# A change to a kernel

A Trainium2 kernel in raw Bass. Each change is traced through the code before it is run; then its result is given, and at the end why.

## The inputs

From the reference program:

~~~python
kernel_name = 'mk_perceiver_d2_seqx_r4_e5e5e0'
~~~

The reference program's inputs, by name, type and shape:

~~~text
x: float32 [32, 64, 256]
ctx_512: float32 [32, 256, 128]
L0_xattn_Wq: float32 [256, 256]
L0_xattn_Wkv: float32 [512, 128]
L0_xattn_Wo: float32 [256, 256]
L0_attn_w_attn: float32 [256, 768]
L0_attn_b_attn: float32 [768]
L0_attn_w_proj: float32 [256, 256]
L0_attn_b_proj: float32 [256]
L0_ffn_w_gate: float32 [1024, 256]
L0_ffn_w_up: float32 [1024, 256]
L0_ffn_w_down: float32 [256, 1024]
L1_xattn_Wq: float32 [256, 256]
L1_xattn_bq: float32 [256]
L1_xattn_Wk: float32 [128, 256]
L1_xattn_bk: float32 [256]
L1_xattn_Wv: float32 [128, 256]
L1_xattn_bv: float32 [256]
L1_attn_W: float32 [768, 256]
L1_attn_b: float32 [768]
L1_ffn_gate_w: float32 [32, 256]
L1_ffn_gate_bias: float32 [32]
L1_ffn_expert_gate: float32 [32, 128, 256]
L1_ffn_expert_up: float32 [32, 128, 256]
L1_ffn_expert_down: float32 [32, 256, 128]
L1_ffn_shared_gate: float32 [256, 256]
L1_ffn_shared_up: float32 [256, 256]
L1_ffn_shared_down: float32 [256, 256]
~~~

## The kernel

This version passes the check below. Parts that the changes do not touch are left out, as marked.

~~~python
import concourse.bass as bass
from concourse import mybir
from contextlib import ExitStack
F32 = mybir.dt.float32
F32R = mybir.dt.float32r
BF16 = mybir.dt.bfloat16
ALU = mybir.AluOpType
ACT = mybir.ActivationFunctionType
AX = mybir.AxisListType
P = 128
BATCH, SEQ, DIM = 32, 64, 256
CTX, CDIM = 256, 128
HEADS = 16
HD = DIM // HEADS
TOK = BATCH * SEQ
NPAIR = TOK // P
HALF = 2
# ... lines 18 to 22 left out
SCALE = float(HD) ** -0.5
NEG = -1e30
GIVEN = {}
def given(s):
    return GIVEN.get(s.name, 0)
# ... lines 28 to 37 left out
def pipeline(eng, body, once=None):
# ... lines 39 to 62 left out
def build(nc, io, out, stages=6):
    with ExitStack() as ctx:
        def sb(name, shape, dt=F32):
            return ctx.enter_context(nc.sbuf_tensor(name, list(shape), dt))
        credits = {"tensor": [], "vector": [], "scalar": [], "gpsimd": []}
        def sem(name, credit=0, by=None):
            s = ctx.enter_context(nc.semaphore(name))
            if credit:
                GIVEN[s.name] = credit
                credits[by].append(s)
            return s
        ps = ctx.enter_context(nc.psum_tensor("ps", [P, 8, 512], F32))
        X = sb("X", [P, NPAIR, DIM])
        ident = sb("ident", [P, P])
        headmask = sb("headmask", [P, 8])
        oddmask = sb("oddmask", [P, 2])
        causal = sb("causal", [P, SEQ])
# ... lines 80 to 87 left out
        hT = sb("hT", [P, 2, HALF, P])
# ... lines 89 to 97 left out
        s_half = sem("s_half")
# ... lines 99 to 118 left out
        const_loads = [
            (ident, io["c_ident"]), (wq1, cin(io["wq1"])), (headmask, io["c_headmask"]),
            (wkv1, io["wkv1"]), (oddmask, io["c_oddmask"]), (wo1, cin(io["wo1"])), (ones, io["c_ones"]),
        ]
        late_loads = [
            (causal, io["c_causal"]),
# ... lines 125 to 133 left out
        def ln_dve(eng, n, i, u, between=None):
# ... lines 135 to 146 left out
            eng.nop(nofuse=True)
            eng.bn_aggr(lnmv[:, u, :], lnstat[:, u, :]).then_inc(ln_mv, 1)
        def ln_dve2(eng, n, i, u, reader=None, _=0):
# ... lines 150 to 153 left out
            eng.tensor_scalar(h[:, u, :], X[:, i, :], lnmv[:, u, 0:1], lnrs[:, u, :],
                              ALU.subtract, ALU.mult).then_inc(ln_h, 1)
        def ln_pool(eng, n, i, u):
            b = NPAIR * n
            eng.wait_ge(ln_mv, b + i + 1)
            eng.tensor_tensor(lneps[:, u, :], lnmv[:, u, 1:2], epsc[:, :], ALU.add).then_inc(ln_eps, 1)
            eng.wait_ge(ln_eps, b + i + 1)
            eng.tensor_tensor(lnrs[:, u, :], lneps[:, u, :], mhalf[:, :], ALU.pow).then_inc(ln_rs, 1)
        def transpose2(eng, dst, src):
            for c in range(HALF):
                ins = eng.transpose(dst[:, c * P:(c + 1) * P], src[:, c * P:(c + 1) * P], ident[:, :])
            return ins
        def ln_pe(eng, n, i, u, bank):
            eng.wait_ge(ln_h, NPAIR * n + i + 1)
            transpose2(eng, ps[:, bank, :], h[:, u, :]).then_inc(ln_T, 1)
        def ln_act(eng, n, i, u, bank, readers=None):
            eng.wait_ge(ln_T, given(ln_T) + lnt[n] + i + 1)
# ... lines 171 to 177 stand in the diff
                xin = io["x"].rearrange("(n p) d -> p n d", p=P)
                sp.dma_start(X[:, 0:2, :], xin[:, 0:2, :]).then_inc(s_x0, 16)
                for dst, src in const_loads:
                    sp.dma_start(dst[:], src).then_inc(s_const, 16)
            @block.vector
            def _(eng):
# ... lines 184 to 189 stand in the diff
            credits[name].clear()
        env = dict(locals())
        number = [0]
        def local(*layers):
            with ExitStack() as stack:
# ... lines 195 to 197 left out
                for layer, *args in layers:
                    layer(nc, ctx, env, *args)
# ... lines 200 to 218 left out
def cross_heads(nc, ctx, env):
    g = env
    sb, sem, ps, X, io = g["sb"], g["sem"], g["ps"], g["X"], g["io"]
    ident, headmask, oddmask, hT = g["ident"], g["headmask"], g["oddmask"], g["hT"]
# ... lines 223 to 225 left out
    wq, wkv, wo = g["wq1"], g["wkv1"], g["wo1"]
# ... lines 227 to 230 left out
    Qs = sb("Qs", [P, 2, HALF, P])
    Qh = sb("Qh", [P, 2, HALF, P], F32R); Ql = sb("Ql", [P, HALF, P])
    Qbh = sb("Qbh", [P, 2, HALF, 2, 8 * SEQ], F32R)
    Qbl = sb("Qbl", [P, 2, HALF, 2, 8 * SEQ], F32R)
    KTh = sb("KTh", [P, 2, HALF, 2 * CTX], F32R); KTl = sb("KTl", [P, 2, HALF, 2 * CTX], F32R)
    V = sb("V", [P, 2, 4, DIM])
    Pr = sb("Pr", [P, 4, 2, CTX])
    PT = sb("PT", [P, 2, 2, 2, P])
    mx = sb("mx", [P, 3, 2])
    den = sb("den", [P, 2, 2, HALF, 4])
    rden = sb("rden", [P, HALF, 4, 2])
    Oe = sb("Oe", [P, 2 * HALF, SEQ])
    OT = sb("OT", [P, 2, 2 * HALF, SEQ])
    On = sb("On", [P, 2, DIM])
    OnT = sb("OnT", [P, 2, HALF, P])
# ... lines 246 to 248 left out
    absw = sb("absw3", [P, 2 * INNER]); part = sb("part3", [P, 3])
    wq3, wsc, wrs, ones = g["wq3"], g["wsc"], g["wrs"], g["ones"]
    SB = [0, 1, 2, 0, 1, 2, 0, 1]
    TB = [3, 4]
    OB = 5
# ... lines 254 to 267 left out
    s_const, s_half, s_w1, s_x = g["s_const"], g["s_half"], g["s_w1"], g["s_x"]
    all_consts = 16 * len(g["const_loads"])
    order = [(half, b, s) for half in range(HALF) for b in range(2) for s in range(2)]
    with nc.Block() as block:
# ... lines 272 to 290 left out
        def _(eng):
            g["give"](eng, "tensor")
            eng.wait_ge(s_const, all_consts)
            def scores(i, u, k):
                half, b, s = order[k]
                if k % 4 == 0:
                    eng.wait_ge(c_qbd, given(c_qbd) + 8 * i + 4 * half + 4)
                    eng.wait_ge(c_ke, 2 * i + half + 1)
                eng.wait_ge(c_exp, given(c_exp) + prev_use(SB, i, k))
                for pl in range(2):
                    p = 2 * s + pl
                    out = ps[:, SB[k], pl * CTX:(pl + 1) * CTX]
                    qh, ql = (q[:, u, half, b, p * P:(p + 1) * P] for q in (Qbh, Qbl))
                    kh, kl = (q[:, u, half, b * CTX:(b + 1) * CTX] for q in (KTh, KTl))
# ... lines 305 to 308 left out
            def turn(i, u, k):
                eng.wait_ge(c_exp, given(c_exp) + NS * i + k + 1)
                eng.wait_ge(c_te, given(c_te) + NS * i + k - 1)
                for pl in range(2):
                    for kt in range(2):
                        ins = eng.transpose(ps[:, TB[k % 2], (2 * pl + kt) * P:(2 * pl + kt + 1) * P],
                                            Pr[:, k % 4, pl, kt * P:(kt + 1) * P], ident[:, :])
                ins.then_inc(c_t, 1)
            def pv(i, u, k):
                half, b, s = order[k]
# ... lines 319 to 322 left out
                r = 2 * half + b
                for pl in range(2):
                    p = 2 * s + pl
                    for kt in range(2):
                        ins = eng.matmul(ps[32 * p:32 * p + 32, OB, r * P:(r + 1) * P],
                                         V[:, u, 2 * b + kt, half * P + 32 * p:half * P + 32 * p + 32],
                                         PT[:, k % 2, pl, kt, :], start=(kt == 0), stop=(kt == 1),
                                         tile_position=(0, 32 * p))
                ins.then_inc(c_pv, 1)
            def qproj(i, u):
                eng.wait_ge(ln_hT, i + 1)
                for m in range(HALF):
# ... lines 335 to 338 left out
            def kproj(i, u, m, ld):
# ... lines 340 to 347 left out
                out, w = ps[:, (FA, FB)[m], :], slice(m * P, (m + 1) * P)
# ... lines 349 to 351 left out
            def vproj(i, u, m):
# ... lines 353 to 356 left out
                for t in range(2):
                    out, c = ps[:, FA, t * DIM:(t + 1) * DIM], slice((2 * m + t) * P, (2 * m + t + 1) * P)
# ... lines 359 to 368 left out
            def tail2(t, u):
                eng.wait_ge(c_on, t + 1)
                transpose2(eng, ps[:, FB, :], On[:, u, :]).then_inc(c_t2, 1)
            def tail3(t, u):
                eng.wait_ge(c_t2e, given(c_t2e) + t + 1)
                for c in range(HALF):
                    ins = eng.matmul(ps[:, FB, 0:DIM], OnT[:, u, c, :], wo[:, c, :],
                                     start=(c == 0), stop=(c == 1))
                ins.then_inc(c_wo, 1)
            def body(i, u, front, mid, tail, ld):
                v = 1 - u
                def step(k):
# ... lines 381 to 386 left out
                    if mid and k >= 3:
                        pv(i, u, k - 3)
                    elif tail and k < 3:
                        pv(i - 1, v, NS - 3 + k)
# ... lines 391 to 417 left out
            def weight_sums():
                eng.wait_ge(q_part, 3)
                eng.wait_ge(c_ke, 4)
                eng.matmul(ps[:, FB, 0:3], ones[:, :], part[:, :], start=True, stop=True).then_inc(q_sum, 1)
# ... lines 422 to 424 left out
        def _(eng):
            g["give"](eng, "vector")
            def rowmax(i, k):
                eng.wait_ge(c_s, given(c_s) + NS * i + k + 1)
                eng.tensor_reduce(mx[:, SB[k], :], ps[:, SB[k], :].rearrange("p (a n) -> p a n", a=2),
                                  AX.X, ALU.max, negate=True).then_inc(c_max, 1)
            def turned(i, k):
                eng.wait_ge(c_t, given(c_t) + NS * i + k + 1)
                eng.wait_ge(c_pv, given(c_pv) + NS * i + k - 1)
                eng.tensor_copy(PT[:, k % 2, :, :, :], ps[:, TB[k % 2], :]).then_inc(c_te, 1)
# ... lines 435 to 438 left out
            def o_out(i, u):
                eng.wait_ge(c_pv, given(c_pv) + NS * i + NS)
                eng.wait_ge(c_t1, given(c_t1) + i - 1)
                O = ps[:, OB, :].rearrange("p (r e q) -> p r e q", r=2 * HALF, e=2)
                eng.tensor_scalar(Oe[:, :, :], O[:, :, 0, :], oddmask[:, 0:1], None,
                                  ALU.mult).then_inc(c_o1, 1)
                eng.wait_ge(c_o1, i + 1)
                eng.scalar_tensor_tensor(out=OT[:, u, :, :], in0=O[:, :, 1, :], scalar=oddmask[:, 1:2],
                                         in1=Oe[:, :, :], op0=ALU.mult, op1=ALU.add).then_inc(c_o2, 1)
            def denominators(t, u):
                eng.wait_ge(c_exp, given(c_exp) + NS * (t + 1))
                for b in range(2):
                    for e in range(2):
                        eng.reciprocal(rden[64 * b:64 * b + 64, :, :, e],
                                       den[64 * e:64 * e + 64, u, b, :, :]).then_inc(c_rd, 1)
            def normalise(t, u):
# ... lines 455 to 457 left out
                eng.tensor_tensor(On[:, u, :].rearrange("p (h d) -> p h d", d=HD),
                                  ps[:, FB, 0:DIM].rearrange("p (h d) -> p h d", d=HD),
                                  rden[:, :, :, :].rearrange("p a b c -> p (a b c)").unsqueeze(2)
                                  .to_broadcast([P, HEADS, HD]), ALU.mult).then_inc(c_on, 1)
            def add_x(t):
                eng.wait_ge(c_wo, given(c_wo) + t + 1)
                eng.tensor_tensor(X[:, t, :], ps[:, FB, 0:DIM], X[:, t, :], ALU.add).then_inc(s_xdone, 1)
            def quantise(t):
                at = bass.ds(QW * t, QW) if not isinstance(t, int) else slice(QW * t, QW * (t + 1))
# ... lines 467 to 472 left out
                eng.nop(nofuse=True)
                for n in range(3):
                    eng.tensor_scalar(rounded[:, n, :], flat[n][:, at], wrs[:, n:n + 1], ROUND, ALU.mult,
                                      ALU.add).then_inc(q_r, 1)
# ... lines 477 to 521 left out
            def weight_scales():
                eng.wait_ge(q_sum, 1)
                eng.tensor_scalar(wsc[:, :], ps[:, FB, 0:3], 1.0 / (DIM * INNER), 1e-5, ALU.mult,
                                  ALU.max).then_inc(q_sc, 1)
                eng.wait_ge(q_sc, 1)
                eng.reciprocal(wrs[:, :], wsc[:, :]).then_inc(q_rs, 1)
# ... lines 528 to 530 left out
            for n in (2, 5):
                eng.tensor_scalar(g["bqs"][n][:, :], g["bqk"][n][:, 0:2], SCALE, None, ALU.mult)
            eng.tensor_copy(g["identb"][:, :], ident[:, :])
        @block.scalar
        def _(eng):
            g["give"](eng, "scalar")
            def exps(i, u, k):
                half, b, s = order[k]
                eng.wait_ge(c_max, NS * i + k + 1)
                eng.wait_ge(c_t, given(c_t) + NS * i + k - 3)
                if k == 0:
                    eng.wait_ge(c_rd, given(c_rd) + 4 * (i - 1))
                for pl in range(2):
                    ins = eng.activation(Pr[:, k % 4, pl, :], ps[:, SB[k], pl * CTX:(pl + 1) * CTX], ACT.Exp,
                                         bias=mx[:, SB[k], pl:pl + 1],
                                         accum_out=den[:, u, b, half, 2 * s + pl:2 * s + pl + 1])
                ins.then_inc(c_exp, 1)
            def q_out(i, u):
# ... lines 549 to 551 left out
                eng.activation(Qs[:, u, :, :], ps[:, FA, 0:DIM], ACT.Copy, scale=SCALE).then_inc(c_qe, 1)
# ... lines 553 to 560 left out
            def v_out(i, u, m):
                eng.wait_ge(c_v, given(c_v) + 2 * i + m + 1)
                eng.wait_ge(c_pv, given(c_pv) + NS * (i - 1))
                eng.activation(V[:, u, 2 * m:2 * m + 2, :], ps[:, FA, :],
# ... lines 565 to 569 left out
            def weight_part(n):
# ... lines 571 to 573 left out
                eng.activation(absw[:, :], raw3[n][:, :, :].rearrange("p c n -> p (c n)"), ACT.Abs,
                               accum_out=part[:, n:n + 1]).then_inc(q_part, 1)
            def body(i, u, front, mid, tail, ld):
                v = 1 - u
                def ex(*ks):
                    if mid:
                        for k in ks:
                            exps(i, u, k)
# ... lines 582 to 615 left out
        def _(eng):
            g["give"](eng, "gpsimd")
            eng.wait_ge(s_half, 2)
# ... lines 619 to 625 left out
            def spread(i, u):
                eng.wait_ge(c_qe, i + 1)
                eng.wait_ge(c_qbd, given(c_qbd) + 8 * i)
                eng.tensor_tensor(Ql[:, :, :], Qs[:, u, :, :], Qh[:, u, :, :].bitcast(F32),
# ... lines 630 to 632 left out
                for half in range(HALF):
                    for src, dst in ((Qh[:, u, :, :].bitcast(F32), Qbh), (Ql[:, :, :], Qbl)):
                        for b in range(2):
                            eng.tensor_tensor(
                                dst[:, u, half, b, :].rearrange("p (j q) -> p j q", q=SEQ),
                                src[:, half, b * SEQ:(b + 1) * SEQ].unsqueeze(1).to_broadcast([P, 8, SEQ]),
                                headmask[:, :].unsqueeze(2).to_broadcast([P, 8, SEQ]),
                                ALU.mult).then_inc(c_qbd, 1)
# ... lines 641 to 648 left out
def self_heads(nc, ctx, env, layer):
    g = env
    sb, sem, ps, X = g["sb"], g["sem"], g["ps"], g["X"]
    ident, headmask, causal, hT = g["ident"], g["headmask"], g["causal"], g["hT"]
# ... lines 653 to 655 left out
    w, bqk, bv = g["wqkv"][layer], g["bqk"][layer], g["bv"][layer]
    proj = layer == 2
    bqs = g["bqs"][layer]
    wproj, bproj = g["wproj"], g["bproj"]
    L = layer - 1
    base = NPAIR * L
# ... lines 662 to 674 stand in the diff
    xb = sb("xb", [P, 2, DIM])
    x_st, x_mv, x_eps, x_rs, x_mean = (g["x_" + k] for k in ("st", "mv", "eps", "rs", "mean"))
# ... lines 677 to 686 stand in the diff
        else:
            GIVEN[g["a_" + name].name] = credit + per_pair[name] * NPAIR
        return g["a_" + name]
# ... lines 690 to 698 stand in the diff
        @block.tensor
        def _(eng):
            g["give"](eng, "tensor")
            def scores(i, u, k):
                if k == 0:
                    eng.wait_ge(a_qe, given(a_qe) + 2 * i + 2)
# ... lines 705 to 729 stand in the diff
                eng.wait_ge(a_qe, given(a_qe) + 2 * i)
                for m in (2, 3, 0, 1):
                    for c in range(2):
                        ins = eng.matmul(ps[:, FQ, m * P:(m + 1) * P], w[:, c, m * P:(m + 1) * P],
                                         hT[:, u, c, :], start=(c == 0), stop=(c == 1))
                ins.then_inc(a_qk, 1)
            def vproj(i, u):
                eng.wait_ge(a_ve, given(a_ve) + 4 * i)
                for c in range(2):
                    ins = eng.matmul(ps[:, FA, DIM:2 * DIM], hT[:, u, c, :], w[:, c, 2 * DIM:3 * DIM],
# ... lines 740 to 746 stand in the diff
                eng.wait_ge(s_xdone, given(s_xdone) + base + t)
                for c in range(HALF):
                    ins = eng.matmul(ps[:, FB, DIM:2 * DIM], OnT[:, u, c, :], wproj[:, c, :],
                                     start=(c == 0), stop=(c == 1))
                ins.then_inc(a_wo, 1)
            def body(i, u, front, mid, tail, late, ld):
# ... lines 753 to 759 left out
                if tail:
                    pv(i - 1, v, 1)
# ... lines 762 to 770 left out
                if mid:
                    pv(i, u, 0)
                if tail and proj:
                    tail3(i - 1, v)
            long_pipeline(eng, body)
        @block.vector
        def _(eng):
# ... lines 778 to 787 stand in the diff
                eng.wait_ge(a_v, given(a_v) + i + 1)
                eng.wait_ge(a_pv, given(a_pv) + 2 * (i - 1))
                for b in range(2):
                    r = slice(SEQ * b, SEQ * (b + 1))
                    for e in range(2):
                        eng.tensor_tensor(
                            V[SEQ * e:SEQ * (e + 1), u, :, b, HD * e:HD * (e + 1)],
                            ps[r, FA, DIM:2 * DIM].rearrange("p (n e d) -> p n e d", e=2, d=HD)[:, :, e, :],
# ... lines 796 to 817 stand in the diff
                    eng.wait_ge(a_xb, given(a_xb) + t + 1)
# ... lines 819 to 825 stand in the diff
                eng.nop(nofuse=True)
                eng.bn_stats(nst[:, u, :], X[:, t, :]).then_inc(x_st, 1)
            def next_mean(t, u):
                eng.wait_ge(x_st, t + 1)
                eng.wait_ge(x_rs, given(x_rs) + t - 1)
                eng.nop(nofuse=True)
# ... lines 832 to 858 left out
                    next_keep(i - 2, u)
                if front:
                    v_out(i + 1, v)
            long_pipeline(eng, body)
# ... lines 863 to 879 stand in the diff
                eng.activation(PT[:, k, :, :], ps[:, TB[k], :], ACT.Copy).then_inc(a_te, 1)
            def qk_out(i, u):
                eng.wait_ge(a_qk, given(a_qk) + i + 1)
                eng.wait_ge(a_kbd, given(a_kbd) + 4 * (i - 1))
                for m in range(2):
                    eng.activation(KT[:, u, m, :], ps[:, FQ, (2 + m) * P:(3 + m) * P], ACT.Identity,
                                   bias=bqk[:, 2 + m:3 + m]).then_inc(a_ke, 1)
                eng.wait_ge(a_s, given(a_s) + 2 * (i - 1))
                for m in range(2):
                    eng.activation(Qs[:, u, m, :], ps[:, FQ, m * P:(m + 1) * P], ACT.Identity,
                                   bias=bqs[:, m:m + 1], scale=SCALE).then_inc(a_qe, 1)
# ... lines 891 to 894 left out
            def body(i, u, front, mid, tail, late, ld):
                v = 1 - u
                if tail:
                    turned(i - 1, 1)
                if front:
                    if not known(i, 1):
# ... lines 901 to 929 stand in the diff
                eng.tensor_tensor(neps[:, u, :], nmv[:, u, 1:2], g["epsc"][:, :], ALU.add).then_inc(x_eps, 1)
                eng.wait_ge(x_eps, t + 1)
                eng.tensor_tensor(g["rs6"][:, bass.ds(t, 1)], neps[:, u, :], g["mhalf"][:, :],
                                  ALU.pow).then_inc(x_rs, 1)
            def body(i, u, front, mid, tail, late, ld):
                v = 1 - u
                if front and not opening(i):
                    ln_pool(eng, L, i + 1, v)
                elif closing(i) and proj:
# ... lines 939 to 950 stand in the diff
def quantised_ffn(nc, ctx, env):
    g = env
    sb, sem, ps, X = g["sb"], g["sem"], g["ps"], g["X"]
    ln_dve, ln_dve2, ln_pool = g["ln_dve"], g["ln_dve2"], g["ln_pool"]
# ... lines 955 to 961 left out
    r = sb("r3", [P, 2, DIM]); xq = sb("xq3", [P, 2, DIM], BF16); xqT = sb("xqT3", [P, 2, HALF, P], BF16)
# ... lines 963 to 965 left out
    GB, UB = [0, 2], [1, 3]
    XT, AT, OB = 4, 5, 6
# ... lines 968 to 974 left out
    with nc.Block() as block:
        @block.tensor
        def _(eng):
            g["give"](eng, "tensor")
            def xt(i, u):
# ... lines 980 to 983 left out
                for c in range(HALF):
                    ins = eng.transpose(out[:, c * P:(c + 1) * P], xq[:, u, c * P:(c + 1) * P], identb[:, :])
                ins.then_inc(f_xt, 1)
            def gu(i, u):
                eng.wait_ge(f_xte, i + 1)
                for q in range(2):
                    eng.wait_ge(f_sg, given(f_sg) + 2 * (i - 1) + q + 1)
                    for c in range(HALF):
# ... lines 992 to 995 left out
                    for c in range(HALF):
# ... lines 997 to 1006 left out
            def down(t, u):
                eng.wait_ge(f_ate, given(f_ate) + t + 1)
                eng.wait_ge(s_xdone, given(s_xdone) + base + t)
                for c in range(8):
                    ins = eng.matmul(ps[:, OB, 0:DIM], aqT[:, u, c, :], wd[:, c, :], start=(c == 0), stop=(c == 7))
# ... lines 1012 to 1024 left out
        def _(eng):
# ... lines 1026 to 1028 left out
            def front1(i, u):
# ... lines 1030 to 1033 left out
                eng.tensor_scalar(ac[:, u, :], am[:, u, :], 1e-5, 1.0 / 127.0, ALU.max, ALU.mult).then_inc(f_ac, 1)
                eng.wait_ge(f_ac, i + 1)
                eng.reciprocal(sc[:, u, :], ac[:, u, :]).then_inc(f_sc, 1)
                eng.wait_ge(f_sg, given(f_sg) + 2 * (i - 1))
                eng.tensor_scalar(dq[:, u, :], wsc[:, :], ac[:, u, :], None, ALU.mult).then_inc(f_dq, 1)
            def mul(i, u, q):
# ... lines 1040 to 1043 left out
                eng.scalar_tensor_tensor(out=a[:, u, q * 512:(q + 1) * 512], in0=ps[:, UB[q], :],
                                         scalar=dq[:, u, 1:2], in1=sg[:, u, q * 512:(q + 1) * 512],
                                         op0=ALU.mult, op1=ALU.mult).then_inc(f_a, 1)
            def amax2(i, u):
# ... lines 1048 to 1051 left out
                eng.tensor_scalar(ac2[:, u, :], am2[:, u, :], 1e-5, 1.0 / 127.0, ALU.max, ALU.mult).then_inc(f_ac2, 1)
                eng.wait_ge(f_ac2, i + 1)
                eng.reciprocal(sc2[:, u, :], ac2[:, u, :]).then_inc(f_sc2, 1)
                eng.tensor_scalar(dq2[:, u, :], wsc[:, 2:3], ac2[:, u, :], None, ALU.mult).then_inc(f_dq2, 1)
            def add_x(t, u):
                eng.wait_ge(f_o, given(f_o) + t + 1)
                eng.wait_ge(f_dq2, t + 1)
                eng.scalar_tensor_tensor(out=X[:, t, :], in0=ps[:, OB, 0:DIM], scalar=dq2[:, u, :],
                                         in1=X[:, t, :], op0=ALU.mult, op1=ALU.add).then_inc(s_xdone, 1)
# ... lines 1061 to 1085 left out
        def _(eng):
# ... lines 1087 to 1094 left out
            def round2(i, u):
                eng.wait_ge(f_sc2, i + 1)
                eng.wait_ge(f_aq, given(f_aq) + i - 1)
                eng.activation(ar[:, u, :], a[:, u, :], ACT.Identity, bias=rnd[:, 0:1],
# ... lines 1099 to 1101 left out
                eng.activation(aq[:, u, :], ar[:, u, :], ACT.Identity, bias=rnd[:, 1:2]).then_inc(f_aq, 1)
# ... lines 1103 to 1125 left out
        def _(eng):
            g["give"](eng, "gpsimd")
            def round1(i, u):
                eng.wait_ge(f_sc, i + 1)
                eng.nop(nofuse=True)
                eng.tensor_scalar(r[:, u, :], h[:, u, :], sc[:, u, :], ROUND, ALU.mult, ALU.add).then_inc(f_r, 1)
                eng.wait_ge(f_r, given(f_r) + i + 1)
                eng.wait_ge(f_xt, given(f_xt) + i - 1)
                eng.nop(nofuse=True)
# ... lines 1135 to 1144 left out
def cross_single(nc, ctx, env):
    g = env
    sb, sem, ps, X, io = g["sb"], g["sem"], g["ps"], g["X"], g["io"]
# ... lines 1148 to 1154 left out
    QT = sb("QT4", [P, 2, HALF, P])
    KT = sb("KT4", [P, 2, HALF, 2 * CTX])
    V = sb("V4", [P, 2, 4, DIM])
    Pr = sb("Pr4", [P, 2, CTX]); PT = sb("PT4", [P, 2, 2, P])
    mx = sb("mx4", [P, 2, 1]); den = sb("den4", [P, 2, 1]); rd = sb("rd4", [P, 2, 1])
    L = 3
    base = NPAIR * L
    SB, TB, LQ, OB = [0, 1], 2, 3, [4, 5]
# ... lines 1163 to 1165 left out
    d_q = sem(n + "q"); d_qe = sem(n + "qe", 3, "scalar"); d_k = sem(n + "k", 3, "tensor"); d_ke = sem(n + "ke", 3, "scalar")
    d_v = sem(n + "v", 3, "tensor"); d_ve = sem(n + "ve", 2, "vector"); d_s = sem(n + "s", 2, "tensor")
    d_max = sem(n + "max"); d_exp = sem(n + "exp", 2, "scalar"); d_t = sem(n + "t", 2, "tensor")
    d_w = sem(n + "w"); d_cxh = sem(n + "cxh"); d_cxl = sem(n + "cxl", 2, "gpsimd")
    d_te = sem(n + "te", 2, "scalar"); d_o = sem(n + "o", 2, "tensor"); d_rd = sem(n + "rd", 2, "vector")
    with nc.Block() as block:
# ... lines 1172 to 1181 left out
        def _(eng):
            g["give"](eng, "tensor")
            def qproj(i, u):
                eng.wait_ge(ln_hT, g["lnt"][L] + i + 1)
                for m in range(HALF):
# ... lines 1187 to 1190 left out
            def kproj(i, u, m, ld):
# ... lines 1192 to 1198 left out
                out, w = ps[:, (FA, FB)[m], :], slice(m * P, (m + 1) * P)
# ... lines 1200 to 1211 left out
            def scores(i, u):
# ... lines 1213 to 1215 left out
                for b in range(2):
                    for c in range(HALF):
                        ins = eng.matmul(ps[64 * b:64 * b + 64, SB[u], 0:CTX], QT[:, u, c, 64 * b:64 * b + 64],
                                         KT[:, u, c, b * CTX:(b + 1) * CTX], start=(c == 0), stop=(c == 1),
                                         tile_position=(0, 64 * b))
# ... lines 1221 to 1228 left out
            def pv(i, u):
# ... lines 1230 to 1232 left out
                for b in range(2):
                    for kt in range(2):
                        ins = eng.matmul(ps[64 * b:64 * b + 64, OB[u], 0:DIM], PT[:, u, kt, 64 * b:64 * b + 64],
                                         V[:, u, 2 * b + kt, :], start=(kt == 0), stop=(kt == 1),
                                         tile_position=(0, 64 * b))
# ... lines 1238 to 1258 left out
        def _(eng):
            g["give"](eng, "vector")
            def rowmax(i, u):
                eng.wait_ge(d_s, given(d_s) + i + 1)
                eng.wait_ge(d_exp, given(d_exp) + i - 1)
                eng.tensor_reduce(mx[:, u, :], ps[:, SB[u], 0:CTX], AX.X, ALU.max, negate=True).then_inc(d_max, 1)
            def v_out(i, u, m):
                eng.wait_ge(d_v, given(d_v) + 2 * i + m + 1)
                eng.wait_ge(d_o, given(d_o) + i - 1)
                eng.tensor_tensor(V[:, u, 2 * m:2 * m + 2, :], ps[:, (FA, FB)[m], :].rearrange("p (t n) -> p t n", t=2),
                                  bv[:, :].unsqueeze(1).to_broadcast([P, 2, DIM]), ALU.add).then_inc(d_ve, 1)
            def add_x(i, u):
                eng.wait_ge(d_exp, given(d_exp) + i + 1)
                eng.reciprocal(rd[:, u, :], den[:, u, :]).then_inc(d_rd, 1)
                eng.wait_ge(d_rd, given(d_rd) + i + 1)
                eng.wait_ge(d_o, given(d_o) + i + 1)
                eng.scalar_tensor_tensor(out=X[:, i, :], in0=ps[:, OB[u], 0:DIM], scalar=rd[:, u, :],
                                         in1=X[:, i, :], op0=ALU.mult, op1=ALU.add).then_inc(s_xdone, 1)
# ... lines 1277 to 1298 left out
        def _(eng):
            g["give"](eng, "scalar")
            def q_out(i, u):
                eng.wait_ge(d_q, i + 1)
                eng.wait_ge(d_s, given(d_s) + i - 1)
                for m in range(HALF):
                    eng.activation(QT[:, u, m, :], ps[:, LQ, m * P:(m + 1) * P], ACT.Identity,
                                   bias=bqk[:, m:m + 1]).then_inc(d_qe, 1)
            def k_out(i, u, m):
                eng.wait_ge(d_k, given(d_k) + 2 * i + m + 1)
                eng.activation(KT[:, u, m, :], ps[:, (FA, FB)[m], :], ACT.Identity,
                               bias=bqk[:, 2 + m:3 + m]).then_inc(d_ke, 1)
# ... lines 1311 to 1314 left out
            def exps(i, u):
                eng.wait_ge(d_max, i + 1)
                eng.wait_ge(d_t, given(d_t) + i - 1)
                eng.wait_ge(d_rd, given(d_rd) + i - 1)
                eng.activation(Pr[:, u, :], ps[:, SB[u], 0:CTX], ACT.Exp, bias=mx[:, u, :],
                               accum_out=den[:, u, :]).then_inc(d_exp, 1)
            def turned(i, u):
                eng.wait_ge(d_t, given(d_t) + i + 1)
                eng.wait_ge(d_o, given(d_o) + i - 1)
                eng.activation(PT[:, u, :, :], ps[:, TB, 0:DIM], ACT.Copy).then_inc(d_te, 1)
# ... lines 1325 to 1367 left out
def router(nc, ctx, env):
    g = env
    sb, sem, ps, X, io = g["sb"], g["sem"], g["ps"], g["X"], g["io"]
# ... lines 1371 to 1391 left out
    before = 5 * NPAIR
# ... lines 1393 to 1440 left out
    def weights_turn(eng, half):
        eng.wait_ge(r_w, half + 1)
# ... lines 1443 to 1447 left out
    def copies_scores(eng):
# ... lines 1449 to 1452 left out
        def scores(half):
            eng.wait_ge(r_lb, half + 1)
            eng.activation(score[:, half * HP:(half + 1) * HP, :].rearrange("p t e -> p (t e)"),
                           ps[:, LB[half], 0:HP * EXPERTS], ACT.Sigmoid).then_inc(r_sc, 1)
# ... lines 1457 to 1467 left out
    def weights_out(eng, half):
        eng.wait_ge(r_t, half + 1)
        eng.activation(WT[:, half * HP * P:(half + 1) * HP * P].rearrange("e (b n) -> e b n", b=2),
                       ps[0:NE, 4:6, :], ACT.Copy).then_inc(r_wt, 1)
    def rows(eng):
        eng.memset(gs[:, :, :], NEG).then_inc(r_c, 1)
        eng.memset(W[:, :, 0:NE - EXPERTS], 1.0).then_inc(r_c, 1)
        with eng.Fori(0, NPAIR // QUAD) as j:
            for q in range(QUAD):
                t = QUAD * j + q
                eng.tensor_scalar(hn[:, t, :], X[:, t, :], mean[:, bass.ds(t, 1)], rs[:, bass.ds(t, 1)],
                                  ALU.subtract, ALU.mult).then_inc(ln_h, 1)
    def routing(eng, half, parts):
# ... lines 1481 to 1485 left out
        if 0 in parts:
            eng.wait_ge(r_sc, half + 1)
# ... lines 1488 to 1514 left out
        if 3 in parts:
# ... lines 1516 to 1521 left out
            eng.tensor_tensor(W[:, T, NE - EXPERTS:NE], msk[:, T, :],
                              tot[:, T, :].to_broadcast([P, HP, EXPERTS]), ALU.mult).then_inc(r_w, 1)
# ... lines 1524 to 1532 left out
    g["route"] = dict(load_first=load_first, transposes_logits=transposes_logits, weights_turn=weights_turn,
                      copies_scores=copies_scores, weights_out=weights_out, low_halves=low_halves, ready=ready,
                      rows=rows, routing=routing, r_wt=r_wt)
def experts(nc, ctx, env):
    g = env
    sb, sem, ps, X, io, out = g["sb"], g["sem"], g["ps"], g["X"], g["io"], g["out"]
# ... lines 1539 to 1547 left out
    GB, UB, OB = [0, 1], [2, 3], [[4, 5], [6, 7]]
# ... lines 1549 to 1560 left out
    def rows(i, n):
# ... lines 1562 to 1571 left out
    with nc.Block() as block:
        @block.sync
        def _(sp):
# ... lines 1575 to 1578 left out
            for s in range(SG):
                def body(e, E, u, ld):
# ... lines 1581 to 1588 left out
                    sp.dma_start(wb[:, u, :], src.to_broadcast([P, 2 * UT])).then_inc(m_wb[u], 16)
# ... lines 1590 to 1665 left out
        def _(eng):
            g["give"](eng, "scalar")
            for s in range(SG):
# ... lines 1669 to 1683 left out
                def body(e, E, u, ld):
# ... lines 1685 to 1696 left out
                    if s and known(e, 2) and e == 1:
                        eng.wait_ge(m_y, 8 * s)
                        eng.dma_start(rows(8 * (s - 1), 8), X[:, 8 * (s - 1):8 * s, :]).then_inc(m_out, 16)
# ... lines 1700 to 1706 left out
                for m in range(2):
                    for tt in range(2):
                        eng.activation(OT[:, 2 * m + tt, :], ps[:, OB[m][tt], :], ACT.Copy).then_inc(m_ot, 1)
        @block.vector
        def _(eng):
            g["give"](eng, "vector")
            for s in range(SG):
# ... lines 1714 to 1721 left out
                def mul(E, tt):
# ... lines 1723 to 1727 left out
                    eng.tensor_tensor(a[:, tt, :], sw[:, tt, :], ps[:, UB[tt], :], ALU.mult).then_inc(m_a, 1)
# ... lines 1729 to 1749 left out
                for q in range(4):
                    eng.wait_ge(m_tt, 4 * s + q + 1)
                    for r in range(2):
                        i = 8 * s + 2 * q + r
                        eng.tensor_tensor(X[:, i, :], ps[:, 4 + q, r * DIM:(r + 1) * DIM], X[:, i, :],
                                          ALU.add).then_inc(m_y, 1)
        @block.gpsimd
        def _(eng):
# ... lines 1758 to 1761 left out
            for s in range(SG):
                def body(e, E, u, ld):
                    if not known(E, 2):
                        eng.wait_ge(m_wb[u], 16 * (ld - 1))
                    for tt in range(2):
                        eng.wait_ge(m_sg, given(m_sg) + 2 * E + tt + 1)
                        eng.wait_ge(m_a, given(m_a) + 2 * (E - 1) + tt + 1)
                        eng.tensor_tensor(sw[:, tt, :], sg[:, tt, :], wb[:, u, tt * UT:(tt + 1) * UT],
                                          ALU.mult).then_inc(m_sw, 1)
                each_expert(eng, s, body)
def layout(inputs):
# ... lines 1773 to 1779 left out
    def part(name, at):
# ... lines 1781 to 1819 left out
~~~

## The check

Each version is built for the chip and then run in the instruction-level simulator with its race detector on. The run must end, and the outputs must be finite and agree with the reference within bounds. A version can fail by a data race, a semaphore race, a deadlock, NaN or inf, wrong values, a read of memory that it has not written, or a refusal by the build. The simulator fills memory that was never written with NaN and refuses most reads of bytes that still belong to an earlier tile. The race detector takes semaphore waits and drains, with what follows from them, as order. Queue order serves between TensorE's matmuls and transposes, except in the row-tile case below; on another engine it does not order a compute instruction's write after an earlier compute instruction's read, whatever the distance. It also counts as data races, when nothing orders them, two engines on one PSUM bank and 32-partition quadrant, reads included; two matmuls from different row tiles of one tiling mode into one bank and quadrant; and two Pool instructions in which different Q7 cores both read or both write the same 16 partitions, the cores being counted from each operand's start partition. A wait on an engine's compute instruction covers its earlier compute instructions. Most reads of SBUF or PSUM bytes last written under another tensor's name are refused, padding included.

## Change 1, to the kernel above

~~~diff
--- before.py
+++ after.py
@@ -171,7 +171,8 @@
             if readers is not None:
                 readers()
             eng.activation(hT[:, u, :, :], ps[:, bank, 0:DIM], ACT.Copy).then_inc(ln_hT, 1)
-        Vs = sb("Vs", [P, 2, HEADS // 2, 2, 2 * HD])
+        Vs = sb("Vs", [P, 2, HEADS // 2, 2, 2 * HD + 2])
+        mask4 = sb("mask4", [P, 4]); s_mask4 = sem("s_mask4")
         with nc.Block() as block:
             @block.sync
             def _(sp):
@@ -184,6 +185,10 @@
                 eng.memset(mhalf[:, :], -0.5).then_inc(s_half, 1)
                 eng.memset(epsc[:, :], EPS).then_inc(s_half, 1)
                 eng.memset(Vs[:, :, :, :, :].rearrange("p u n b c -> p (u n b c)"), 0.0).then_inc(s_half, 1)
+                eng.wait_ge(s_half, 3)
+                for e in range(2):
+                    eng.memset(Vs[SEQ * e:SEQ * (e + 1), :, :, :, 2 * HD + e].rearrange("p u n b -> p (u n b)"),
+                               1.0).then_inc(s_half, 1)
         def give(eng, name):
             for s in credits[name]:
                 eng.sem_inc(s, given(s))
@@ -662,13 +667,13 @@
     HP = HEADS // 4
     Qs = sb("Qs", [P, 2, HALF, P])
     KT = sb("KT", [P, 2, HALF, P])
-    Kbd = sb("Kbd", [P, 2, HALF, 2, 8 * SEQ])
+    Kbd = sb("Kbd", [P, 2, HALF, 2, 4 * SEQ])
+    mask4, s_mask4 = g["mask4"], g["s_mask4"]
     V = g["Vs"]
     Sm = sb("Sm", [P, 2, 8 * SEQ])
     Pr = sb("Pr", [P, 2, 8 * SEQ])
     PT = sb("PT", [P, 2, HP, P])
     mx = sb("mx", [P, 2, 8])
-    den = sb("den", [P, 2, HEADS])
     rden = sb("rden", [P, HEADS])
     On = sb("On", [P, 2, DIM])
     OnT = sb("OnT", [P, 2, HALF, P])
@@ -677,10 +682,10 @@
     nst = sb("nst", [P, 2, 6]); nmv = sb("nmv", [P, 2, 2]); neps = sb("neps", [P, 2, 1])
     SB = [0, 1]
     TB = [2, 3]
-    OB = 4
+    OB, OW = 4, 2 * HD + 2
     FA, FQ, FB = 5, 6, 7
-    per_pair = {"qk": 1, "ke": 2, "qe": 2, "kbd": 4, "v": 1, "ve": 4, "s": 2, "m": 2, "max": 2, "exp": 4, "t": 2,
-                "te": 2, "pv": 2, "rd": 1, "on": 2, "t2": 1, "t2e": 1, "wo": 1, "xb": 1}
+    per_pair = {"qk": 1, "ke": 2, "qe": 2, "kbd": 4, "v": 1, "ve": 4, "s": 2, "m": 2, "max": 2, "sub": 2, "exp": 2, "t": 2,
+                "te": 2, "pv": 2, "rd": 1, "on": 1, "t2": 1, "t2e": 1, "wo": 1, "xb": 1}
     def counter(name, credit=0, by=None):
         if layer == 2:
             g["a_" + name] = sem("a_" + name, credit, by)
@@ -690,9 +695,9 @@
     a_qk = counter("qk"); a_ke = counter("ke"); a_qe = counter("qe"); a_kbd = counter("kbd", 4, "gpsimd")
     a_v = counter("v"); a_ve = counter("ve")
     a_s = counter("s", 2, "tensor"); a_m = counter("m", 2, "vector"); a_max = counter("max")
-    a_exp = counter("exp", 4, "scalar")
+    a_sub = counter("sub"); a_exp = counter("exp", 2, "scalar")
     a_t = counter("t", 2, "tensor"); a_te = counter("te", 2, "scalar"); a_pv = counter("pv", 2, "tensor")
-    a_rd = counter("rd", 1, "vector"); a_on = counter("on")
+    a_rd = counter("rd"); a_on = counter("on")
     a_t2 = counter("t2", 1, "tensor"); a_t2e = counter("t2e", 1, "scalar"); a_wo = counter("wo", 2, "tensor")
     a_xb = counter("xb")
     with nc.Block() as block:
@@ -705,25 +710,29 @@
                 eng.wait_ge(a_kbd, given(a_kbd) + 4 * i + 2 * k + 2)
                 eng.wait_ge(a_m, given(a_m) + 2 * (i - 1) + k + 1)
                 for b in range(2):
-                    ins = eng.matmul(ps[SEQ * b:SEQ * (b + 1), SB[k], :], Qs[:, u, k, SEQ * b:SEQ * (b + 1)],
-                                     Kbd[:, u, k, b, :], start=True, stop=True, tile_position=(0, SEQ * b))
+                    for r in range(2):
+                        rows = slice(64 * r, 64 * r + 64)
+                        ins = eng.matmul(ps[SEQ * b:SEQ * (b + 1), SB[r], 4 * SEQ * k:4 * SEQ * (k + 1)],
+                                         Qs[rows, u, k, SEQ * b:SEQ * (b + 1)], Kbd[rows, u, k, b, :],
+                                         start=True, stop=True, tile_position=(64 * r, SEQ * b))
                 ins.then_inc(a_s, 1)
             def turn(i, u, k):
                 eng.wait_ge(a_te, given(a_te) + 2 * (i - 1) + k + 1)
+                eng.wait_ge(a_exp, given(a_exp) + 2 * i + k + 1)
                 for j in range(HP):
-                    if j % 2 == 0:
-                        eng.wait_ge(a_exp, given(a_exp) + 4 * i + 2 * k + j // 2 + 1)
                     ins = eng.transpose(ps[:, TB[k], j * P:(j + 1) * P], Pr[:, k, j * P:(j + 1) * P], ident[:, :])
                 ins.then_inc(a_t, 1)
             def pv(i, u, k):
                 if k == 0:
-                    eng.wait_ge(a_on, given(a_on) + 2 * i)
+                    eng.wait_ge(a_on, given(a_on) + i)
                     eng.wait_ge(a_ve, given(a_ve) + 4 * i + 4)
                 eng.wait_ge(a_te, given(a_te) + 2 * i + k + 1)
                 for j in range(HP):
                     n = HP * k + j
-                    ins = eng.matmul(ps[:, OB, SEQ * n:SEQ * (n + 1)], PT[:, k, j, :],
-                                     V[:, u, n, :, :].rearrange("p b c -> p (b c)"), start=True, stop=True)
+                    for b in range(2):
+                        q = slice(SEQ * b, SEQ * (b + 1))
+                        ins = eng.matmul(ps[q, OB, OW * n:OW * (n + 1)], PT[:, k, j, q], V[:, u, n, b, :],
+                                         start=True, stop=True, tile_position=(0, SEQ * b))
                 ins.then_inc(a_pv, 1)
             def qkproj(i, u):
                 eng.wait_ge(ln_hT, g["lnt"][L] + i + 1)
@@ -740,7 +749,7 @@
                                      start=(c == 0), stop=(c == 1))
                 ins.then_inc(a_v, 1)
             def tail2(t, u):
-                eng.wait_ge(a_on, given(a_on) + 2 * t + 2)
+                eng.wait_ge(a_on, given(a_on) + t + 1)
                 transpose2(eng, ps[:, FB, :], On[:, u, :]).then_inc(a_t2, 1)
             def tail3(t, u):
                 eng.wait_ge(a_t2e, given(a_t2e) + t + 1)
@@ -778,10 +787,13 @@
             g["give"](eng, "vector")
             def mask(i, k):
                 eng.wait_ge(a_s, given(a_s) + 2 * i + k + 1)
-                eng.wait_ge(a_exp, given(a_exp) + 4 * (i - 1) + 2 * k + 2)
+                eng.wait_ge(a_exp, given(a_exp) + 2 * (i - 1) + k + 1)
                 S = Sm[:, k, :].rearrange("p (h n) -> p h n", n=SEQ)
-                eng.tensor_tensor(S, ps[:, SB[k], :].rearrange("p (h n) -> p h n", n=SEQ),
-                                  causal[:, :].unsqueeze(1).to_broadcast([P, 8, SEQ]), ALU.add).then_inc(a_m, 1)
+                eng.tensor_tensor(Sm[:, k, :].rearrange("p (r h n) -> p r h n", r=2, n=SEQ),
+                                  ps[:, SB[0]:SB[0] + 2, 4 * SEQ * k:4 * SEQ * (k + 1)].rearrange(
+                                      "p r (h n) -> p r h n", n=SEQ),
+                                  causal[:, :].unsqueeze(1).unsqueeze(1).to_broadcast([P, 2, 4, SEQ]),
+                                  ALU.add).then_inc(a_m, 1)
                 eng.wait_ge(a_m, given(a_m) + 2 * i + k + 1)
                 eng.tensor_reduce(mx[:, k, :], S, AX.X, ALU.max, negate=True).then_inc(a_max, 1)
             def v_out(i, u):
@@ -796,22 +808,20 @@
                             bv[r, :].rearrange("p (n e d) -> p n e d", e=2, d=HD)[:, :, e, :],
                             ALU.add).then_inc(a_ve, 1)
             def normalise(t, u):
-                eng.wait_ge(a_exp, given(a_exp) + 4 * t + 4)
-                eng.wait_ge(a_on, given(a_on) + 2 * t)
-                eng.reciprocal(rden[:, :], den[:, u, :]).then_inc(a_rd, 1)
+                eng.wait_ge(a_pv, given(a_pv) + 2 * t + 2)
+                eng.wait_ge(a_on, given(a_on) + t)
+                O = ps[:, OB, 0:8 * OW].rearrange("p (n c) -> p n c", c=OW)
+                eng.reciprocal(rden[:, :].rearrange("p (n e) -> p n e", e=2), O[:, :, 2 * HD:OW]).then_inc(a_rd, 1)
                 eng.wait_ge(a_rd, given(a_rd) + t + 1)
-                eng.wait_ge(a_pv, given(a_pv) + 2 * t + 2)
                 if proj:
                     eng.wait_ge(a_t2, given(a_t2) + t - 1)
                 else:
                     eng.wait_ge(s_xdone, given(s_xdone) + base + t - 1)
-                for b in range(2):
-                    r = slice(SEQ * b, SEQ * (b + 1))
-                    eng.tensor_tensor(
-                        On[r, u, :].rearrange("p (n e d) -> p n e d", e=2, d=HD),
-                        ps[r, OB, :].rearrange("p (n b e d) -> p n b e d", b=2, e=2, d=HD)[:, :, b, :, :],
-                        rden[r, :].rearrange("p (n e) -> p n e", e=2).unsqueeze(3).to_broadcast([SEQ, 8, 2, HD]),
-                        ALU.mult).then_inc(a_on, 1)
+                eng.tensor_tensor(
+                    On[:, u, :].rearrange("p (n e d) -> p n e d", e=2, d=HD),
+                    O[:, :, 0:2 * HD].rearrange("p n (e d) -> p n e d", d=HD),
+                    rden[:, :].rearrange("p (n e) -> p n e", e=2).unsqueeze(3).to_broadcast([P, 8, 2, HD]),
+                    ALU.mult).then_inc(a_on, 1)
             def add_x(t, u):
                 if proj:
                     eng.wait_ge(a_wo, given(a_wo) + t + 1)
@@ -819,7 +829,7 @@
                     eng.tensor_tensor(X[:, t, :], ps[:, FB, DIM:2 * DIM], xb[:, u, :],
                                       ALU.add).then_inc(s_xdone, 1)
                 else:
-                    eng.wait_ge(a_on, given(a_on) + 2 * t + 2)
+                    eng.wait_ge(a_on, given(a_on) + t + 1)
                     eng.tensor_tensor(X[:, t, :], On[:, u, :], X[:, t, :], ALU.add).then_inc(s_xdone, 1)
             def next_stats(t, u):
                 eng.wait_ge(s_xdone, given(s_xdone) + base + t + 1)
@@ -863,17 +873,10 @@
         @block.scalar
         def _(eng):
             g["give"](eng, "scalar")
-            def exps(i, u, k, part):
-                if part == 0:
-                    eng.wait_ge(a_max, given(a_max) + 2 * i + k + 1)
-                    eng.wait_ge(a_t, given(a_t) + 2 * (i - 1) + k + 1)
-                    if k == 0:
-                        eng.wait_ge(a_rd, given(a_rd) + i - 1)
-                for h in range(4 * part, 4 * part + 4):
-                    n = slice(SEQ * h, SEQ * (h + 1))
-                    ins = eng.activation(Pr[:, k, n], Sm[:, k, n], ACT.Exp, bias=mx[:, k, h:h + 1],
-                                         accum_out=den[:, u, 8 * k + h:8 * k + h + 1])
-                ins.then_inc(a_exp, 1)
+            def exps(i, k):
+                eng.wait_ge(a_sub, given(a_sub) + 2 * i + k + 1)
+                eng.wait_ge(a_t, given(a_t) + 2 * (i - 1) + k + 1)
+                eng.activation(Pr[:, k, :], Sm[:, k, :], ACT.Exp).then_inc(a_exp, 1)
             def turned(i, k):
                 eng.wait_ge(a_t, given(a_t) + 2 * i + k + 1)
                 eng.wait_ge(a_pv, given(a_pv) + 2 * (i - 1) + k + 1)
@@ -901,29 +904,35 @@
                         eng.wait_ge(a_v, given(a_v) + i)
                     ln_act(eng, L, i + 1, v, FA)
                 if mid:
-                    exps(i, u, 0, 0)
-                    exps(i, u, 0, 1)
+                    exps(i, 0)
                 if front:
                     qk_out(i + 1, v)
                 if mid:
                     turned(i, 0)
-                    exps(i, u, 1, 0)
                 if tail and proj:
                     ot_out(i - 1, v)
                 if mid:
-                    exps(i, u, 1, 1)
+                    exps(i, 1)
             long_pipeline(eng, body)
         @block.gpsimd
         def _(eng):
             g["give"](eng, "gpsimd")
+            if layer == 2:
+                eng.tensor_tensor(mask4[:, :], headmask[:, 0:4], headmask[:, 4:8], ALU.add).then_inc(s_mask4, 1)
+            eng.wait_ge(s_mask4, 1)
+            def centre(i, k):
+                eng.wait_ge(a_max, given(a_max) + 2 * i + k + 1)
+                S = Sm[:, k, :].rearrange("p (h n) -> p h n", n=SEQ)
+                eng.tensor_tensor(S, S, mx[:, k, :].unsqueeze(2).to_broadcast([P, 8, SEQ]),
+                                  ALU.add).then_inc(a_sub, 1)
             def spread(i, u, half):
                 eng.wait_ge(a_ke, given(a_ke) + 2 * i + half + 1)
                 eng.wait_ge(a_s, given(a_s) + 2 * (i - 1))
                 for b in range(2):
                     eng.tensor_tensor(
                         Kbd[:, u, half, b, :].rearrange("p (j q) -> p j q", q=SEQ),
-                        KT[:, u, half, b * SEQ:(b + 1) * SEQ].unsqueeze(1).to_broadcast([P, 8, SEQ]),
-                        headmask[:, :].unsqueeze(2).to_broadcast([P, 8, SEQ]),
+                        KT[:, u, half, b * SEQ:(b + 1) * SEQ].unsqueeze(1).to_broadcast([P, 4, SEQ]),
+                        mask4[:, :].unsqueeze(2).to_broadcast([P, 4, SEQ]),
                         ALU.mult).then_inc(a_kbd, 1)
             def next_scale(t, u):
                 eng.wait_ge(x_mv, t + 1)
@@ -939,12 +948,15 @@
                     ln_pool(eng, L + 1, 0, v)
                 if mid:
                     spread(i, u, 1)
+                    centre(i, 0)
                 if tail and proj:
                     eng.wait_ge(a_wo, given(a_wo) + i - 2)
                     eng.wait_ge(s_xdone, given(s_xdone) + base + i - 2)
                     eng.tensor_tensor(xb[:, v, :], X[:, i - 1, :], bproj[:, :], ALU.add).then_inc(a_xb, 1)
                 if late and not proj:
                     next_scale(i - 2, u)
+                if mid:
+                    centre(i, 1)
                 if front:
                     spread(i + 1, v, 0)
             long_pipeline(eng, body)
~~~

### Trace

**Step 1, the hunks in order.**
1. `Vs` gets 34 columns per (u, n, b). `mask4` and `s_mask4` are new.
2. The Vector engine zeroes `Vs`, waits `s_half` 3, and writes ones into column 32+e of rows 64e to 64e+63.
3. `Kbd` shrinks to 4*SEQ, and `den` is removed.
4. `OW` = 34. `per_pair` gains sub 2, and exp becomes 2, on 1.
5. Counters: `a_sub` is new, the `a_exp` credit is 2, and `a_rd` has no credit.
6. `scores`: K=64 row tiles write both banks 0 and 1, columns 256k to 256k+255. `turn` has one `a_exp` wait, and `pv` uses column tiles and 34-wide outputs in bank 4.
7. `tail2` waits for one `a_on` per pair.
8. `mask` reads banks 0 and 1 in one instruction.
9. `normalise` takes denominators from bank 4. `add_x` has a new count.
10. Scalar: one `exps` per k.
11. GpSimd: `mask4`, `centre`, and a narrower `spread`. `centre(i, 0)` follows `spread(i, u, 1)`, and `centre(i, 1)` stands before `spread(i + 1, v, 0)`.

**Step 2, ones in Vs.** Are the ones ordered after the zeroes? The three earlier increments give 3, and `eng.wait_ge(s_half, 3)` covers the zero memset. The indexed view has steps 544, 68 and 34, counts 2, 8 and 2, so it merges into one run of 32 elements with step 34. The final count is 5. The printed GpSimd wait is `s_half` 2, still met by the same first two increments. `v_out` writes columns 16e to 16e+15, so columns 32 and 33 survive. Row block e carries the keys of head 2n+e, so column 32+e sums exactly that head's probabilities.

**Step 3, mask4 and Kbd.** A partition of head h in its half has its one in column h mod 4 of `mask4`. Row tile r then holds heads 4r to 4r+3. The result for head 8k+4r+j lands in bank r, column 256k+64j. The rearrangement `p (r h n)` stores it in `Sm[:, k]` at 64(4r+j), the same place as before the change. `mask4` is written in layer 2 on GpSimd, and `eng.wait_ge(s_mask4, 1)` precedes its readers. Layer 5 finds the value already 1.

**Step 4, row tiles.** Do two row tiles meet in one bank? r=0 always writes bank `SB[0]`=0 and r=1 always bank 1, for either k and b. b selects partitions 0-63 or 64-127. The PSUM page of the Trainium skill warns of two row tiles in one bank and quadrant, and this layout avoids that. Each output is 256 fp32 inside one bank.

**Step 5, sharing of banks between the engines.** Before the change, k=0 owned bank 0 and k=1 owned bank 1. Now `mask(i, 0)` reads banks 0 and 1, columns 0-255, and `scores(i, u, 1)` writes banks 0 and 1, columns 256-511. Distinct columns do not help: the PSUM page of the Trainium skill states that accesses by two engines to one bank and quadrant collide whatever the address.

What orders the two? Take i=5, without the credits of `a_m`. `scores(5, u, 1)` waits `a_m` for 2*4+1+1 = 10, which is `mask(4, 1)`. The increment of `mask(5, 0)` is number 11, so it is not covered. In the other direction, `mask(5, 0)` waits `a_s` for 2*5+0+1 = 11, which is `scores(5, u, 0)` only; `scores(5, u, 1)` is number 12. The direct waits order neither way.

**Step 6, indirect order for that pair.** `scores(i, u, 1)` also waits `a_kbd` for 4i+4, the end of `spread(i, u, 1)`. On GpSimd the lines are `spread(i, u, 1)` and then `centre(i, 0)`. The wait on `a_max` that proves `mask(i, 0)` stands behind the spread, so it contributes nothing. `spread` itself waits `a_ke` and `a_s` of 2(i-1), neither of which covers `mask(i, 0)`.

Could `ln_pool(eng, L, i + 1, v)` help? It waits `ln_mv` from Vector, whose body order is left out. It runs only with `front`. In the last trip, i=15, `front` is false. In layer 5 `closing(i) and proj` is false too, so GpSimd reaches `spread(15, u, 1)` without such a wait.

On the tensor queue, a `turn(i, u, 0)` ahead of `scores(i, u, 1)` would supply the order through `a_exp`. Those body lines are left out. The printed `pv(i - 1, v, 1)` waits only `a_te` of trip i-1, which does not reach `mask(i, 0)`.

**Step 7, the opposite pair.** `mask(i-1, 1)` reads both banks, and `scores(i, u, 0)` writes both. Its `a_m` wait is 2(i-1)+1, so `mask(i-1, 1)` is not directly covered. However, `spread(i, u, 0)` follows `centre(i-1, 1)` on GpSimd. That centre waits `a_max` of `mask(i-1, 1)`, and `scores(i, u, 0)` waits the `a_kbd` of that spread. This pair is ordered, and the contrast with step 6 is the missing link there.

**Step 8, Sm and mx.** `centre` writes Sm in place after `a_max`. `exps` waits `a_sub` 2i+k+1. `mask(i+1, k)` waits `a_exp` 2i+k+1 before rewriting Sm and mx, and so comes after both Pool and Scalar readers. All operands of `centre` are SBUF, legal for GpSimd. Masked entries stay near -1e30 and give 0 after Exp.

**Step 9, bank 4 and counts.** `pv` uses 8*34 = 272 columns. `tile_position=(0, 64b)` is one row tile. `normalise(t)` waits `a_pv` 2t+2, and `pv(i, u, 0)` waits `a_on` i, after the last Vector reader of trip i-1. `rden` is rewritten after `a_on` t. All 16 denominators are written by the ones columns. The removed `den` takes its `a_rd` guard with it, and rden is used by Vector alone. For layer 5, exp starts from 2+32 and on from 16, which fit the new increments.

**Step 10, progress.** `centre(i, 0)` needs `scores(i, u, 0)`, whose spread came one body earlier. `centre(i, 1)` needs scores from `spread(i, u, 1)`, already issued. The printed parts show no cycle. `Kbd` shrinks by 8 KiB.

**Step 11, weighing.** The arithmetic, counts and operand rules hold. The one fault is the unordered pair `mask(i, 0)` against `scores(i, u, 1)` in banks 0 and 1. Only the omitted order of the tensor body could hide it, by placing the second scores behind `turn(i, u, 0)`. The two-bank split was made without changing the `a_m` wait. The forecast is a data race by PSUM bank conflict.

Verdict before the run: it fails with a data race (chance of passing: 22 in 100).

### Result

The version failed with a data race.

~~~text
PsumBankConflict: PSUM bank conflict (core 0): PE WRITE(ps) and the earlier DVE READ(ps) both use PSUM bank 0, partitions 0-31, and nothing orders them: the earlier instruction is DVE instruction #803 and engine PE is only synchronized with DVE instructions through #801.
Prior Instruction I-2758 : DVE TensorTensor wait:S[a_exp]>=31 out=[dt.float32@Sm_2_set:[[1024, 128], [1, 512]]] in=[dt.float32@ps_set:[[4096, 128], [512, 2], [1, 256]], dt.float32@causal_set:[[64, 128], [0, 2], [0, 4], [1, 64]]] op=AluOpType.add  update:S[a_m]++1
Current Instruction I-2465 :  PE Matmult wait:S[a_m]>=32 out=[dt.float32@ps_set+256:[[4096, 64], [1, 256]]] in=[dt.float32@Kbd_2_set+1536:[[2048, 64], [1, 256]], dt.float32@Qs_2_set+384:[[512, 64], [1, 64]]] start_tensor_calc=True stop_tensor_calc=True tile_size=(64, 64) tile_position=(0, 0) 
~~~

## Trying a fix

Steps 5 and 6 found this fault. With the `a_m` credit of 2, PE's 32 is `scores(15, u, 1)`. DVE's `a_exp` 31 is `mask(15, 0)`, whose increment brings `a_m` to 33, one past that wait. The scores wait must count every mask issued before it: `2 * i + k`.

~~~diff
--- before.py
+++ after.py
@@ -709,5 +709,5 @@
                     eng.wait_ge(a_qe, given(a_qe) + 2 * i + 2)
                 eng.wait_ge(a_kbd, given(a_kbd) + 4 * i + 2 * k + 2)
-                eng.wait_ge(a_m, given(a_m) + 2 * (i - 1) + k + 1)
+                eng.wait_ge(a_m, given(a_m) + 2 * i + k)
                 for b in range(2):
                     for r in range(2):
~~~

Now `scores(i, u, 1)` waits for `mask(i, 0)`, and `scores(i, u, 0)` for `mask(i-1, 1)`, so banks 0 and 1 alternate strictly. The first wait is met by the credit, and layer 5's base of 34 fits. A deadlock would need Vector to wait, ahead of `mask(i, 0)`, for tensor work behind the second scores. The order of those bodies is left out, but the report first appears at trip 15, so earlier trips were likely ordered that way already. A later hidden fault remains possible. Chance of passing: 80 in 100.

The patched version passed the check.

The pass confirms that the raised `a_m` wait closes the reported pair and that no deadlock or later fault was hidden, though the patched version was not run on a chip. The patch cures the fault: for k=1 the wait now covers `mask(i, 0)`, which reads both banks that the second scores write. For k=0 the raised count only states directly the order that step 7 found through `a_kbd`, so the cure did not need that half. The overlap of `scores(i, u, 1)` with `mask(i, 0)`, which was the fault, is what the patch rules out; the rest of the change stays. By the printed lines, `centre(i, 0)` placed before `spread(i, u, 1)` would also order the pair, through `a_max` and `a_kbd`; that was not run.

## Why change 1 failed

The rule that decides the case goes by PSUM bank and quadrant, so distinct columns do not help; the check and the PSUM page of the Trainium skill both state it. Before the change the old wait was enough, because k=0 owned bank 0 and k=1 owned bank 1.

By the PSUM page, a TensorE write overlapping a VectorE read of one bank and quadrant raises `PSUM_COLLISION` and can return wrong data, so a chip is exposed as well (not run).

The trace in hindsight. The forecast was right. Step 5 decided it with the direct waits. Step 6 tested the indirect order through `a_kbd` and found that `centre(i, 0)` stands after `spread(i, u, 1)`. It picked the last trip, but argued it for layer 5; the reported instructions are in layer 2, where `closing(i) and proj` may run another `ln_pool`. That this gives no order rested on unprinted Vector lines, and the result settles it. The doubt about the omitted tensor body order is settled too: no `turn(i, u, 0)` protected this pair. Earlier trips were likely ordered through the `ln_pe` wait on `ln_h`. Step 10 on progress also leaned on left-out bodies; the patched version ran to the end with the stricter wait.

To carry over. When a change makes a matmul group or its reader span PSUM banks that used to alternate between groups, recount each bank-release wait against the last reader of any of those banks in the quadrants written, in the final trip as well, whatever the columns. A chain of other waits serves as well, if it holds in every trip.
